# A change to a kernel

A Trainium2 kernel in raw Bass. Each change is traced through the code before it is run; then its result is given, and at the end why.

## The inputs

From the reference program:

~~~python
kernel_name = 'mk_decoder_preln_d4_seqx_r8_1f1ff6'
~~~

The reference program's inputs, by name, type and shape:

~~~text
x: float32 [8, 256, 128]
ctx_1024: float32 [8, 512, 128]
mask_BxSxS2_ik1: int32 [8, 256, 512]
mask_SxS2_ik0: int32 [256, 512]
L0_attn_wq: float32 [128, 1024]
L0_attn_wk_down: float32 [128, 64]
L0_attn_wv_down: float32 [128, 64]
L0_attn_wk_up: float32 [32, 128]
L0_attn_wv_up: float32 [32, 128]
L0_attn_wo: float32 [1024, 128]
L0_xattn_w_q: float32 [128, 128]
L0_xattn_w_k: float32 [128, 128]
L0_xattn_w_v: float32 [128, 128]
L0_xattn_w_o: float32 [128, 128]
L0_ffn_gate_w: float32 [16, 128]
L0_ffn_w1: float32 [16, 128, 512]
L0_ffn_w2: float32 [16, 512, 128]
L1_attn_Wq: float32 [8, 128, 16]
L1_attn_bq: float32 [8, 16]
L1_attn_Wk: float32 [8, 128, 16]
L1_attn_bk: float32 [8, 16]
L1_attn_Wv: float32 [8, 128, 16]
L1_attn_bv: float32 [8, 16]
L1_attn_Wc2q: float32 [8, 16, 8]
L1_attn_bc2q: float32 [8, 8]
L1_attn_Wo: float32 [128, 128]
L1_attn_bo: float32 [128]
L1_attn_g1: float32 [128]
L1_attn_beta1: float32 [128]
L1_attn_g2: float32 [128]
L1_attn_beta2: float32 [128]
L1_attn_W1: float32 [128, 512]
L1_attn_b1: float32 [512]
L1_attn_Wm: float32 [512, 8]
L1_attn_bm: float32 [8]
L1_attn_Wqo: float32 [8, 512]
L1_attn_bqo: float32 [512]
L1_attn_W2: float32 [512, 128]
L1_attn_b2: float32 [128]
L1_xattn_Wq: float32 [128, 128]
L1_xattn_bq: float32 [128]
L1_xattn_Wk: float32 [128, 128]
L1_xattn_bk: float32 [128]
L1_xattn_Wv: float32 [128, 128]
L1_xattn_bv: float32 [128]
L1_xattn_Wo: float32 [128, 128]
L1_xattn_bo: float32 [128]
L1_ffn_gate_query: float32 [16, 128]
L1_ffn_log_temp: float32 []
L1_ffn_w1: float32 [16, 128, 512]
L1_ffn_b1: float32 [16, 512]
L1_ffn_w2: float32 [16, 512, 128]
L1_ffn_b2: float32 [16, 128]
L2_attn_Wq: float32 [128, 1024]
L2_attn_Wkv: float32 [128, 512]
L2_attn_Wo: float32 [1024, 128]
L2_attn_bo: float32 [128]
L2_xattn_Wq: float32 [128, 128]
L2_xattn_bq: float32 [128]
L2_xattn_Wk: float32 [128, 128]
L2_xattn_bk: float32 [128]
L2_xattn_Wv: float32 [128, 128]
L2_xattn_bv: float32 [128]
L2_ffn_gate_w: float32 [8, 128]
L2_ffn_expert_gate: float32 [8, 352, 128]
L2_ffn_expert_up: float32 [8, 352, 128]
L2_ffn_expert_down: float32 [8, 128, 352]
L2_ffn_shared_gate: float32 [352, 128]
L2_ffn_shared_up: float32 [352, 128]
L2_ffn_shared_down: float32 [128, 352]
L3_attn_Wa: float32 [3072, 128]
L3_attn_Wout_w: float32 [128, 1024]
L3_attn_Wout_b: float32 [128]
L3_xattn_Wq: float32 [128, 128]
L3_xattn_bq: float32 [128]
L3_xattn_Wk: float32 [128, 128]
L3_xattn_bk: float32 [128]
L3_xattn_Wv: float32 [128, 128]
L3_xattn_bv: float32 [128]
L3_xattn_Wo: float32 [128, 128]
L3_xattn_bo: float32 [128]
L3_ffn_router_w: float32 [32, 128]
L3_ffn_router_b: float32 [32]
L3_ffn_weights1: float32 [32, 128, 32]
L3_ffn_bias1: float32 [32, 32]
L3_ffn_weights2: float32 [32, 32, 128]
L3_ffn_bias2: float32 [32, 128]
~~~

## The kernel

This version passes the check below. Parts that the changes do not touch are left out, as marked.

~~~python
import concourse.bass as bass
from concourse import mybir
from concourse.alu_op_type import AluOpType as ALU
from contextlib import ExitStack
import numpy as np
F32 = mybir.dt.float32
BF16 = mybir.dt.bfloat16
I32 = mybir.dt.int32
U32 = mybir.dt.uint32
ACT = mybir.ActivationFunctionType
AX = mybir.AxisListType.X
P = 128
B = 8
S = 256
QT = S // P
# ... lines 16 to 21 stand in the diff
MASKED = -1e30
class Step:
    def __init__(self, sem, per_pass):
        self.sem, self.per_pass = sem, per_pass
    def after(self, b, k):
        return b * self.per_pass + (k + 1)
def wait_step(eng, step, b, k):
    eng.wait_ge(step.sem, step.after(b, k))
class Semaphores:
    def __init__(self, nc, ctx, prefix):
        self.nc, self.ctx, self.prefix, self.used, self.steps = nc, ctx, prefix, [], []
    def __call__(self, name):
        self.used.append(self.ctx.enter_context(self.nc.semaphore(self.prefix + name)))
        return self.used[-1]
    def step(self, name, per_pass):
        self.steps.append(Step(self(name), per_pass))
        return self.steps[-1]
    def start(self, eng):
        for step in self.steps:
            eng.sem_inc(step.sem, 1)
# ... lines 42 to 54 left out
def attention(nc, x_sb, const, w, cfg):
    H, hd, nkeys = cfg["heads"], cfg["hd"], cfg["nkeys"]
    causal, cross, rope = cfg.get("causal"), cfg.get("cross"), cfg.get("rope")
    masked, latent = cfg.get("masked"), cfg.get("latent")
    mask_each = cfg.get("mask_each")
    masked = masked or mask_each
# ... lines 61 to 67 left out
    small = hd < 32
    gh = 4 if small else hpc
    groups = H // gh
    hpu = 1 if nkeys == KX else 2
    units = H // hpu
# ... lines 73 to 79 left out
    with ExitStack() as ctx:
        sb = lambda n, s, d=F32: ctx.enter_context(nc.sbuf_tensor(cfg["name"] + n, s, d))
        ps = lambda n, s, d=F32: ctx.enter_context(nc.psum_tensor(cfg["name"] + n, s, d))
        sem = Semaphores(nc, ctx, cfg["name"])
# ... lines 84 to 92 left out
        if latent:
            k_up = sb("k_up", [64, nkc, P])
            v_up = sb("v_up", [64, vcols])
            lat = sb("lat", [64, 2, S])
# ... lines 97 to 106 left out
        if mask_each:
            row_max = sb("row_max", [P, QT])
            some = sb("some", [P, QT])
            some_diag = sb("some_diag", [P, QT, P], BF16)
            some_row = sb("some_row", [P, S])
# ... lines 112 to 116 left out
        xT = sb("xT", [P, S])
        src = sb("src", [P, KX]) if cross else xT
        if small:
            whole = {"q": sb("q_whole", [P, S]), "k": sb("k_whole", [P, nkeys])}
            rest = {"q": sb("q_rest", [P, S]), "k": sb("k_rest", [P, nkeys])}
# ... lines 122 to 127 stand in the diff
            qm = sb("qm", [P, 2, H, S])
            kT = sb("kT", [P, 2, nkc, nkeys])
        v = sb("v", [P, 2, nkt, H, 32]) if small else sb("v", [P, 2, nkt, vcols])
# ... lines 131 to 145 stand in the diff
            items += [("some", 0, "act")]
# ... lines 147 to 150 left out
        else:
            for c in range(nqc):
# ... lines 153 to 182 stand in the diff
        qm_done = sem.step("qm_done", H)
        if small:
            q_split = sem.step("q_split", 4)
# ... lines 186 to 198 stand in the diff
        per_sum = 2 if small else 1
        sum_steps = sem.step("sum_steps", per_sum * groups)
        o_done = sem.step("o_done", groups)
        y_full = sem.step("y_full", 1)
        x_done = sem.step("x_done", QT * (2 if out_bias else 1))
# ... lines 204 to 211 left out
            loads += [(b_o[:], w["b_o"].broadcast_to([P, P]))]
# ... lines 213 to 260 stand in the diff
            eng.tensor_tensor(part[:, 0, :], x[:], zero, ALU.add).then_inc(steps.sem, 1)
            wait_step(eng, steps, b, 1)
            eng.tensor_tensor(r[:], x[:], part[:, 0, :], ALU.subtract).then_inc(steps.sem, 1)
            wait_step(eng, steps, b, 2)
            eng.tensor_tensor(part[:, 1, :], r[:], zero, ALU.add).then_inc(steps.sem, 1)
            wait_step(eng, steps, b, 3)
            eng.tensor_tensor(part[:, 2, :], r[:], part[:, 1, :], ALU.subtract).then_inc(steps.sem, 1)
        with nc.Block() as block:
            @block.sync
            def _(sp):
# ... lines 271 to 273 left out
                if masked and not mask_each:
                    sp.dma_start(mask_in[:, 0, :], w["mask_q"]).then_inc(mask_loaded, 16)
                    sp.wait_ge(mask_made, 1)
# ... lines 277 to 285 stand in the diff
                            wait_step(sp, mask_steps, b, 0)
                            sp.dma_start(mask_in[:], w["masks"][bass.ds(b, 1)].rearrange("a p m k -> p (a m) k")).then_inc(
                                masks_in.sem, 16)
                    if kind == "split":
                        wait_step(sp, q_split, b, 4)
                        sp.dma_start(q_dram[0:3].rearrange("i p k -> p i k"), parts["q"][:]).then_inc(q_stored.sem, 16)
                        sp.dma_start(q_dram[3:5].rearrange("i p k -> p i k"), parts["q"][:, 0:2, :]).then_inc(
# ... lines 293 to 308 stand in the diff
            def _(pool):
                pool.memset(m_rows[:], 0.0).then_inc(ready, 1)
                pool.memset(mparts[:], 0.0).then_inc(ready, 1)
                if small:
# ... lines 313 to 318 stand in the diff
                if rope:
                    pool.wait_ge(weights, nloads)
                def step(kind, k, b, par):
                    if kind == "ln":
                        wait_step(pool, ln_done, b, QT * 2 + 1)
# ... lines 324 to 337 stand in the diff
                            out = qm[r, par, cfg["pairs"][items[k][1]][j], :] if is_q else kT[r, par, items[k][1], :]
                            pool.tensor_tensor(out, turned[r, k % 2, 0, :], turned[r, k % 2, 1, :],
                                               ALU.add).then_inc((qm_done if is_q else k_turned).sem, 1)
                passes(pool, step)
            @block.vector
            def _(dve):
                dve.wait_ge(ready, n_ready)
# ... lines 345 to 353 left out
                def step(kind, k, b, par):
                    if kind == "ln":
# ... lines 356 to 360 left out
                            dve.bn_aggr(mean_var[:, t, :], stats[:, t, :]).then_inc(ln_done.sem, 1)
# ... lines 362 to 368 stand in the diff
                        if mask_each:
# ... lines 370 to 375 left out
                            dve.tensor_reduce(row_max[:], mask_q[:], AX, ALU.max).then_inc(mask_steps.sem, 1)
                            wait_step(dve, mask_steps, b, 3)
                            dve.tensor_scalar(some[:], row_max[:], 0.5 * MASKED_FINITE, None, ALU.is_gt).then_inc(mask_steps.sem, 1)
                            wait_step(dve, mask_steps, b, 4)
                            for t in range(QT):
# ... lines 381 to 400 stand in the diff
                            elif kind == "q":
                                wait_step(dve, k_turned, b, 0)
                            elif a >= 2:
                                wait_step(dve, k_turned, b, 2 * (a - 1))
# ... lines 405 to 411 stand in the diff
                                if not small:
                                    last = dve.tensor_tensor(v[:, par, t, :], bank[:, t * P:(t + 1) * P], b_v[:], ALU.add)
                                    continue
# ... lines 415 to 451 stand in the diff
                            dve.memset(fill[:], 0.0)
# ... lines 453 to 457 left out
                        wait_step(dve, sum_steps, b, per_sum * (g + 1))
# ... lines 459 to 465 stand in the diff
                                              outputs(groups, par)[:, 0, t * P:(t + 1) * P].rearrange("p (a k) -> p a k", a=1),
                                              ALU.add).then_inc(x_done.sem, 1)
                        if out_bias:
                            wait_step(dve, x_done, b, QT)
                            for t in range(QT):
                                dve.tensor_tensor(x_sb[:, bass.ds(b * QT + t, 1), :], x_sb[:, bass.ds(b * QT + t, 1), :],
                                                  b_o[:].rearrange("p (a k) -> p a k", a=1), ALU.add).then_inc(x_done.sem, 1)
                passes(dve, step)
            @block.scalar
# ... lines 475 to 500 stand in the diff
                            if hpc == 1:
                                last = act.activation(qm[:, par, a, :], bank[:, 0:S], ACT.Copy)
                            else:
# ... lines 504 to 510 stand in the diff
                            elif a == 0 and mask_each:
                                two_back(act, t_full, b)
# ... lines 513 to 530 stand in the diff
# ... lines 531 to 534 left out
# ... lines 535 to 540 stand in the diff
                pe.wait_ge(ready, n_ready)
# ... lines 542 to 544 left out
                def step(kind, k, b, par):
# ... lines 546 to 556 stand in the diff
                                last = pe.transpose(bank[:, t * P:(t + 1) * P], xn[:, t, :], const["ident"][:])
                        elif kind == "some":
                            wait_step(pe, mask_steps, b, mask_steps.per_pass)
                            for t in range(QT):
# ... lines 561 to 571 stand in the diff
                                last = pe.matmul(bank[:, S:2 * S], w_qr[:, a * P:(a + 1) * P], xT[:], start=True, stop=True)
                        elif kind == "k":
# ... lines 574 to 580 stand in the diff
# ... lines 581 to 583 left out
                        elif kind == "v":
                            width = min(BANK, vcols)
                            for j in range(BANK // width):
# ... lines 587 to 592 left out
                                else:
# ... lines 594 to 614 stand in the diff
                                seen_keys = P * (t + 1) if causal else nkeys
# ... lines 616 to 620 left out
# ... lines 621 to 631 stand in the diff
                            wait_step(pe, exp_done, b, 0)
                        for j in range(hpu):
                            h = u * hpu + j
                            for col, t, q0, nq in pieces:
# ... lines 636 to 645 stand in the diff
                                    last = pe.matmul(out[:, 0:P], const["ident_bf"][:], const["causal_k"][:], start=False,
                                                     stop=True, skip_group_check=True)
                        last.then_inc(t_full.sem, 1)
# ... lines 649 to 655 stand in the diff
                        for i, (col, t, q0, nq) in enumerate(pieces):
# ... lines 657 to 678 left out
                    if kind == "project":
                        wait_step(pe, o_done, b, groups)
# ... lines 681 to 689 left out
def normalize_all(nc, x_sb, xn, xT, const, name, to_dram=None):
    with ExitStack() as ctx:
        sb = lambda n, s, d=F32: ctx.enter_context(nc.sbuf_tensor(name + n, s, d))
        sem = Semaphores(nc, ctx, name)
# ... lines 694 to 740 left out
def ffn_argmax_experts(nc, x_sb, const, w, cfg):
# ... lines 742 to 746 left out
    with ExitStack() as ctx:
        sb = lambda n, s, d=F32: ctx.enter_context(nc.sbuf_tensor(cfg["name"] + n, s, d))
        sem = Semaphores(nc, ctx, cfg["name"])
        xn = sb("xn", [P, NT, P])
        xT = sb("xT", [P, NT * P])
# ... lines 752 to 766 left out
        ps = ctx.enter_context(nc.psum_tensor(cfg["name"] + "ps", [P, 8, BANK], F32))
# ... lines 768 to 772 left out
        t_full, x_done = sem.step("t_full", 1), sem.step("x_done", 1)
# ... lines 774 to 868 left out
def ffn_dense_experts(nc, x_sb, const, w, cfg):
# ... lines 870 to 874 left out
    with ExitStack() as ctx:
        sb = lambda n, s, d=F32: ctx.enter_context(nc.sbuf_tensor(cfg["name"] + n, s, d))
        sem = Semaphores(nc, ctx, cfg["name"])
        xn = sb("xn", [P, NT, P])
        xT = sb("xT", [P, NT * P])
# ... lines 880 to 896 left out
        ps = ctx.enter_context(nc.psum_tensor(cfg["name"] + "ps", [P, 8, BANK], F32))
# ... lines 898 to 905 left out
        t_full, x_done = sem.step("t_full", 1), sem.step("x_done", 1)
# ... lines 907 to 1040 left out
def ffn_capacity_experts(nc, x_sb, const, w, cfg):
# ... lines 1042 to 1046 left out
    PT = PLACES // P
    with ExitStack() as ctx:
        sb = lambda n, s, d=F32: ctx.enter_context(nc.sbuf_tensor(cfg["name"] + n, s, d))
        sem = Semaphores(nc, ctx, cfg["name"])
        xn = sb("xn", [P, NT, P])
        xT = sb("xT", [P, NT * P])
# ... lines 1053 to 1056 left out
        small = sb("small", [P, 6, NT])
# ... lines 1058 to 1063 left out
        zeros = sb("zeros", [P, PT, P])
# ... lines 1065 to 1068 left out
        back = sb("back", [P, NT, P])
        slot_dram = nc.dram_tensor(cfg["name"] + "slot_dram", (PLACES, P), F32, kind="Internal").ap()
        y_dram = nc.dram_tensor(cfg["name"] + "y_dram", (PLACES, P), F32, kind="Internal").ap()
        ps = ctx.enter_context(nc.psum_tensor(cfg["name"] + "ps", [P, 8, BANK], F32))
# ... lines 1073 to 1081 left out
        x_done = sem("x_done")
# ... lines 1083 to 1228 left out
        sb = lambda n, s, d=F32: ctx.enter_context(nc.sbuf_tensor(cfg["name"] + n, s, d))
        sem = Semaphores(nc, ctx, cfg["name"])
        xn = sb("xn", [P, NT, P])
        xT = sb("xT", [P, NT * P])
# ... lines 1233 to 1258 left out
        ps = ctx.enter_context(nc.psum_tensor(cfg["name"] + "ps", [P, 8, BANK], F32))
# ... lines 1260 to 1439 left out
def attention_fidelity(nc, x_sb, y_all, const, w, name):
    H, HD, NQ = 8, 16, 8
# ... lines 1442 to 1444 left out
        sb = lambda n, s, d=F32: ctx.enter_context(nc.sbuf_tensor(name + n, s, d))
        sem = Semaphores(nc, ctx, name)
# ... lines 1447 to 1454 left out
        xn, xT = sb("xn", [P, QT, P]), sb("xT", [P, S])
# ... lines 1456 to 1467 left out
        mx, negm = sb("mx", [P, H, QT]), sb("negm", [P, H, QT])
# ... lines 1469 to 1472 left out
        ps = ctx.enter_context(nc.psum_tensor(name + "ps", [P, 8, BANK], F32))
        loaded, ready = sem("loaded"), sem("ready")
        ln_done, ln_pool = sem.step("ln_done", 3 * QT + 1), sem.step("ln_pool", 1)
        made = sem.step("made", 6)
        copied = sem.step("copied", 6)
        v_out, c_steps, normed = sem.step("v_out", 1), sem.step("c_steps", 4), sem.step("normed", 1)
        masked = sem.step("masked", 2 * H)
# ... lines 1480 to 1485 left out
        sum_steps, o_done = sem.step("sum_steps", 4), sem.step("o_done", 2)
# ... lines 1487 to 1698 left out
def fidelity_tail(nc, x_sb, y_all, const, w, name):
    FF, NQ = 512, 8
# ... lines 1701 to 1703 left out
        sb = lambda n, s, d=F32: ctx.enter_context(nc.sbuf_tensor(name + n, s, d))
        sem = Semaphores(nc, ctx, name)
# ... lines 1706 to 1715 left out
        qmT, turns, whole = sb("qmT", [NQ, BANK]), sb("turns", [NQ, BANK]), sb("whole", [NQ, BANK])
        folded, neg = sb("folded", [NQ, BANK]), sb("neg", [NQ, BANK])
        tanh, cosine, qeT = sb("tanh", [NQ, BANK]), sb("cosine", [NQ, BANK]), sb("qeT", [NQ, BANK])
        quarter = sb("quarter", [NQ, 1])
        ffT = sb("ffT", [P, BANK])
        ps = ctx.enter_context(nc.psum_tensor(name + "ps", [P, 8, BANK], F32))
# ... lines 1722 to 1725 left out
        f_full, f_out, t_full, y_done = sem.step("f_full", 1), sem.step("f_out", 1), sem.step("t_full", 1), sem.step("y_done", 1)
# ... lines 1727 to 1820 left out
        sem = Semaphores(nc, ctx, name)
# ... lines 1822 to 1836 left out
    const = {n: ctx.enter_context(nc.sbuf_tensor("const_" + n, list(a.shape), BF16 if n in BF16_CONSTS else F32))
             for n, a in const_in.items()}
    with ExitStack() as own:
        sem = Semaphores(nc, own, "start_")
# ... lines 1841 to 1855 left out
def decoder(nc, x, out, const_in, layers):
    steps = {"L0f": ffn_capacity_experts, "L1f": ffn_choosing_experts, "L2f": ffn_dense_experts, "L3f": ffn_argmax_experts,
             "L1a": attention_fidelity_layer}
    with ExitStack() as ctx:
        x_sb = ctx.enter_context(nc.sbuf_tensor("x_sb", [P, NT, P], F32))
        const = load_constants(nc, ctx, x_sb, x, const_in)
# ... lines 1862 to 1867 left out
        with nc.semaphore("stored") as stored, nc.Block() as block:
# ... lines 1869 to 1941 left out
    order=[h for p in pairs for h in p]
    half=lambda a: np.concatenate([a[...,32:],a[...,:32]],-1)
# ... lines 1944 to 2004 left out
        return nc.dram_tensor(name, arrays[name].shape, mybir.dt.from_np(arrays[name].dtype), kind="ExternalInput").ap()
# ... lines 2006 to 2017 left out
~~~

## The check

Each version is built for the chip and then run in the instruction-level simulator with its race detector on. The run must end, and the outputs must be finite and agree with the reference within bounds. A version can fail by a data race, a semaphore race, a deadlock, NaN or inf, wrong values, a read of memory that it has not written, or a refusal by the build. The simulator fills memory that was never written with NaN and refuses most reads of bytes that still belong to an earlier tile. The race detector takes semaphore waits and drains, with what follows from them, as order. Queue order serves between TensorE's matmuls and transposes, except in the row-tile case below; on another engine it does not order a compute instruction's write after an earlier compute instruction's read, whatever the distance. It also counts as data races, when nothing orders them, two engines on one PSUM bank and 32-partition quadrant, reads included; two matmuls from different row tiles of one tiling mode into one bank and quadrant; and two Pool instructions in which different Q7 cores both read or both write the same 16 partitions, the cores being counted from each operand's start partition. A wait on an engine's compute instruction covers its earlier compute instructions. Most reads of SBUF or PSUM bytes last written under another tensor's name are refused, padding included.

## Change 1, to the kernel above

~~~diff
--- before.py
+++ after.py
@@ -16,6 +16,10 @@
 NT = B * QT
 KX = 512
 EPS = 1e-5
+QUARTER = 4
+MAX_ROW = 96
+M_LATER = 2
+M1_AT = 1
 RING = 8
 BANK = 512
 MASKED_FINITE = -1e9
@@ -122,6 +126,8 @@
             parts = {"q": sb("q_parts", [P, 3, S], BF16), "k": sb("k_parts", [P, 3, nkeys], BF16)}
             q_dram = nc.dram_tensor(cfg["name"] + "q_dram", [5, P, S], BF16)
             k_dram = nc.dram_tensor(cfg["name"] + "k_dram", [3, P, nkeys], BF16)
+            zeros = nc.dram_tensor(cfg["name"] + "zeros", [3, H, S], BF16)
+            m_dram = nc.dram_tensor(cfg["name"] + "m_dram", [2, 3, H, S], BF16)
             q_stack = sb("q_stack", [P, 2, H, S], BF16)
             k_stack = sb("k_stack", [P, 2, H, nkeys], BF16)
         else:
@@ -131,15 +137,16 @@
         mx = sb("mx", [P, QT, H])
         mrest = sb("mrest", [P, 2, QT, H])
         mparts = sb("mparts", [P, QT, 8, 16], BF16)
-        m_rows = sb("m_rows", [P, 2, S], BF16)
+        m_rows = sb("m_rows", [P, 2, 2, S], BF16)
         p_ring = sb("p_ring", [P, RING, 2 * BANK])
         sums = sb("sums", [P, 2, S])
         oT = sb("oT", [P, groups, S])
-        ps_ring = ps("ps_ring", [P, 2, BANK])
+        banks = 3 if small else 2
+        ps_ring = ps("ps_ring", [P, banks, BANK])
         ps_t = ps("ps_t", [P, 2, 2 * BANK])
-        ps_o = ps("ps_o", [P, 2, 2, S])
+        ps_o = ps("ps_o", [P, 4 - banks, 2, S])
         weights = sem("weights")
-        n_ready = 5 if small else 3
+        n_ready = 6 if small else 3
         ready = sem("ready")
         items = [("x", None, "act")]
         if mask_each:
@@ -153,30 +160,33 @@
                 items += [("q", c, "dve" if rope or mask_each else "act")]
         for c in range(nkc):
             items += [("k", c, "dve" if rope else "act")]
+        early = len(items) if small else 0
         vblk = max(1, nkt * vcols // BANK)
         for c in range(vblk):
             items += [("v", c, "dve" if qk_bias else "act")]
         first_s = len(items)
+        halves = 2 if H > 1 else 1
+        half_of = lambda h: h // (H // halves)
         for h in range(H):
             if hpu == 2:
                 items += [("s", (h, None), "dve")]
             else:
                 items += [("s", (h, 0), "dve"), ("s", (h, 1), "dve")]
-        items += [("m", None, "dve")]
-        n_act = sum(i[2] == "act" for i in items)
-        n_dve = sum(i[2] == "dve" for i in items)
-        ring_full = sem.step("ring_full", len(items))
-        act_took = sem.step("act_took", n_act)
-        dve_took = sem.step("dve_took", n_dve)
-        took = {"act": act_took, "dve": dve_took}
-        order = {}
-        seen = {"act": 0, "dve": 0}
-        for n, it in enumerate(items):
-            seen[it[2]] += 1
-            order[n] = seen[it[2]]
-        last_of = {}
-        for n, it in enumerate(items):
-            last_of[it[0]] = (it[2], order[n])
+            if (h + 1) % (H // halves) == 0:
+                items += [("m", half_of(h), "dve")]
+        stage = [0 if n < early else 2 if it[0] == "m" else 1 for n, it in enumerate(items)]
+        full = [sem.step(f"full_{st}_", max(1, stage.count(st))) for st in (0, 1, 2)]
+        took = {(who, st): sem.step(f"{who}_took_{st}_", max(1, sum(i[2] == who and stage[n] == st for n, i in enumerate(items))))
+                for who in ("act", "dve") for st in (0, 1, 2)}
+        def item(kind, which=0):
+            return [n for n, i in enumerate(items) if i[0] == kind][which]
+        def made(eng, b, n):
+            wait_step(eng, full[stage[n]], b, sum(stage[m] == stage[n] for m in range(n + 1)))
+        def taken(eng, b, n):
+            key = (items[n][2], stage[n])
+            wait_step(eng, took[key], b, sum((items[m][2], stage[m]) == key for m in range(n + 1)))
+        def took_sem(n):
+            return took[items[n][2], stage[n]].sem
         src_loaded = sem.step("src_loaded", 16)
         ln_done = sem.step("ln_done", 3 * QT + 1)
         ln_pool = sem.step("ln_pool", 1)
@@ -186,13 +196,15 @@
             k_split = sem.step("k_split", 4)
             q_stored = sem.step("q_stored", 32)
             k_stored = sem.step("k_stored", 16)
-            q_stacked = sem.step("q_stacked", 48)
-            k_stacked = sem.step("k_stacked", 48)
+            zeros_stored = sem("zeros_stored")
+            m_stored = [sem.step(f"m_stored_{j}_", 16) for j in range(halves)]
+            m_stacked = [sem.step(f"m_stacked_{j}_", 16) for j in range(halves)]
+            stacked = [sem.step(f"stacked_{j}_", 7 * 16) for j in range(H // QUARTER)]
         k_turned = sem.step("k_turned", 2 * nkc)
         v_added = sem.step("v_added", nkt)
         masks_in = sem.step("masks_in", 16)
         mask_steps = sem.step("mask_steps", 4 + QT)
-        m_steps = sem.step("m_steps", 5)
+        m_steps = sem.step("m_steps", 5 * halves)
         t_full = sem.step("t_full", units)
         exp_done = sem.step("exp_done", units)
         pv_done = sem.step("pv_done", groups)
@@ -213,48 +225,86 @@
         nloads = 16 * len(loads)
         mask_loaded = sem("mask_loaded")
         mask_made = sem("mask_made")
-        def ring(n, par):
-            return ps_ring[:, (par * len(items) + n) % 2, :]
         def outputs(g, par):
-            return ps_o[:, (par * (groups + 1) + g) % 2]
+            return ps_o[:, 0 if small else (par * (groups + 1) + g) % 2]
         def two_back(eng, step, b):
             if not (isinstance(b, int) and b == 0):
                 wait_step(eng, step, b - 1, 0)
-        front = [("ln", 0)]
+        ahead, front = [], []
+        (ahead if small else front).append(("ln", 0))
         for n, it in enumerate(items):
-            if n == first_s and small:
-                front.append(("split", 0))
+            if n == early and small:
+                ahead.append(("split", 0))
             if it[0] == "m":
-                front.append(("negate", 0))
-            front.append(("item", n))
-        rear, g = [], 0
-        for u in range(units + 3):
+                front.append(("negate", it[1]))
+            (ahead if n < early else front).append(("item", n))
+        m_first = front.index(("item", item("m")))
+        if halves == 2:
+            front.remove(("item", item("m", 1)))
+            front.insert(m_first + M_LATER, front.pop(m_first))
+        rear, g, unread = [], 0, []
+        for u in range(units + 4):
             if u < units:
                 rear.append(("scores", u))
             if u == 1:
                 rear.append(("project", 0))
+            if u == 2:
+                rear.append(("add", 0))
+            rear += [("outputs", k) for k in unread]
+            unread = []
             while g < groups and last_unit(g) + 2 <= u:
                 rear.append(("values", g))
+                unread.append(g)
                 g += 1
-        both = []
+        head = 10 if small else 0
+        both = [(kind, k, 1) for kind, k in front[:head]]
+        front = front[head:]
+        after_scores = {0: 0, 2: 1, 3: 2, 4: 3, 5: 4}
+        stack_after = {9: (0,), 10: (1,), 12: (2,), 15: (3,)}
         for i, (kind, k) in enumerate(rear):
-            both.append((kind, k, -1 if kind == "project" else 0))
+            both.append((kind, k, -1 if kind in ("project", "add") else 0))
+            if halves == 2 and i == M1_AT:
+                both.append(("item", item("m", 1), 0))
             places = max(1, len(rear) * 9 // 10)
             both += [(f[0], f[1], 1) for j, f in enumerate(front) if min(j * places // len(front), len(rear) - 1) == i]
+            if small and kind == "scores":
+                if k in after_scores:
+                    both.append(ahead[after_scores[k]] + (2,))
+                both += [("stack", j, 2) for j in stack_after.get(k, ())]
+        furthest = 2 if small else 1
+        rounds = (B - 1 - furthest) // 2
+        order = [(k, off) for kind, k, off in both if kind == "item"]
+        bank_of, before = {}, {}
+        for pos, (n, off) in enumerate(order):
+            bank_of[n] = pos % banks
+            earlier = [q for q in range(pos) if q % banks == pos % banks]
+            wrap = [q for q in range(len(order)) if q % banks == pos % banks]
+            if earlier:
+                before[n] = (order[earlier[-1]][0], off - order[earlier[-1]][1])
+            else:
+                before[n] = (order[wrap[-1]][0], off + 1 - order[wrap[-1]][1])
+        def previous(n, b):
+            last_n, back = before[n]
+            steps = 0
+            while isinstance(b, int) and not 0 <= b - back < B:
+                last_n, back = before[last_n][0], back + before[last_n][1]
+                steps += 1
+                if steps > 2 * len(items):
+                    return None, 0
+            return last_n, back
         def passes(eng, emit):
-            for kind, k in front:
-                emit(kind, k, 0, 0)
-            for kind, k, off in both:
-                if off >= 0:
-                    emit(kind, k, off, off)
-            with eng.Fori(0, (B - 2) // 2) as i:
+            def straight(seq):
+                for kind, k, off in both:
+                    if 0 <= seq + off < B:
+                        emit(kind, k, seq + off, (seq + off) % 2)
+            for seq in range(-furthest, 1):
+                straight(seq)
+            with eng.Fori(0, rounds) as i:
                 for c in (1, 2):
                     for kind, k, off in both:
                         emit(kind, k, i * 2 + (c + off), (c + off) % 2)
-            for kind, k, off in both:
-                if off <= 0:
-                    emit(kind, k, B - 1 + off, (B - 1 + off) % 2)
-            emit("project", 0, B - 1, (B - 1) % 2)
+            for seq in range(2 * rounds + 1, B + 1):
+                straight(seq)
         def split(eng, name, steps, b):
             x, r, part = whole[name], rest[name], parts[name]
             zero = const["zero"][:].broadcast_to(list(x.shape))
@@ -277,9 +327,11 @@
                     sp.dma_start(mask_in[:, 0, :], w["mask_k"]).then_inc(mask_loaded, 16)
                 if small:
                     sp.wait_ge(ready, n_ready)
+                    sp.dma_start(zeros[:], q_stack[MAX_ROW:MAX_ROW + 3, 0]).then_inc(zeros_stored, 16)
                 def step(kind, k, b, par):
                     if kind == "ln" and cross:
-                        wait_step(sp, took[last_of["v"][0]], b, 0)
+                        if not (isinstance(b, int) and b == 0):
+                            taken(sp, b - 1, item("v", -1))
                         sp.dma_start(src[:], w["ctxT"][bass.ds(b, 1)].rearrange("a p k -> p (a k)")).then_inc(
                             src_loaded.sem, 16)
                         if mask_each:
@@ -293,16 +345,15 @@
                             q_stored.sem, 16)
                         wait_step(sp, k_split, b, 4)
                         sp.dma_start(k_dram[:].rearrange("i p k -> p i k"), parts["k"][:]).then_inc(k_stored.sem, 16)
-                        wait_step(sp, q_stored, b, 32)
-                        for a in range(3):
-                            sp.dma_start(q_stack[24 * a:24 * a + 24, par],
-                                         q_dram[a:a + 3].rearrange("i (d h) k -> (i d) h k", h=H)
-                                         ).then_inc(q_stacked.sem, 16)
-                        wait_step(sp, k_stored, b, 16)
-                        for a in range(3):
-                            sp.dma_start(k_stack[24 * a:24 * a + 24, par],
-                                         k_dram[:].rearrange("i (d h) k -> (i d) h k", h=H)
-                                         ).then_inc(k_stacked.sem, 16)
+                    if kind == "item" and small and items[k][0] == "m":
+                        half = items[k][1]
+                        heads = slice(H // halves * half, H // halves * (half + 1))
+                        taken(sp, b, k)
+                        sp.dma_start(m_dram[half].rearrange("i h k -> (i h) k"), m_rows[0:3 * H, half, 0]).then_inc(
+                            m_stored[half].sem, 16)
+                        wait_step(sp, m_stored[half], b, 16)
+                        sp.dma_start(q_stack[MAX_ROW:MAX_ROW + 3, par, heads], m_dram[half][:, heads]).then_inc(
+                            m_stacked[half].sem, 16)
                 if cross:
                     passes(sp, step)
             @block.gpsimd
@@ -313,6 +364,8 @@
                     pool.memset(v[:], 1.0).then_inc(ready, 1)
                     pool.memset(q_stack[:], 0.0).then_inc(ready, 1)
                     pool.memset(k_stack[:], 0.0).then_inc(ready, 1)
+                    pool.wait_ge(ready, 5)
+                    pool.memset(k_stack[MAX_ROW:], 1.0).then_inc(ready, 1)
                 else:
                     pool.memset(qm[:], 0.0).then_inc(ready, 1)
                 pool.wait_ge(ready, n_ready)
@@ -324,14 +377,14 @@
                         pool.tensor_tensor(rstd[:], mean_var[:, :, 1], const["minus_half"][:, 0:QT],
                                            ALU.pow).then_inc(ln_pool.sem, 1)
                     if kind == "split":
-                        wait_step(pool, act_took, b, order[[i[0] for i in items].index("k")])
-                        wait_step(pool, k_stored, b, 0)
-                        two_back(pool, t_full, b)
+                        taken(pool, b, item("k"))
+                        for quarter in stacked:
+                            wait_step(pool, quarter, b, 0)
                         split(pool, "k", k_split, b)
                     if kind == "item" and rope and items[k][0] in "qk":
                         if k == 1:
                             two_back(pool, t_full, b)
-                        wait_step(pool, dve_took, b, order[k])
+                        taken(pool, b, k)
                         for j in range(2):
                             r = slice(64 * j, 64 * j + 64)
                             is_q = items[k][0] == "q"
@@ -362,7 +415,7 @@
                         wait_step(dve, ln_done, b, 2 * QT)
                         dve.tensor_scalar(mean_var[:, :, 1], mean_var[:, :, 1], EPS, None, ALU.add).then_inc(ln_done.sem, 1)
                         wait_step(dve, ln_pool, b, 1)
-                        wait_step(dve, ring_full, b, 0)
+                        wait_step(dve, full[stage[0]], b, 0)
                         for t in range(QT):
                             dve.tensor_scalar(xn[:, t, :], x_sb[:, bass.ds(b * QT + t, 1), :], mean_var[:, t, 0:1],
                                               rstd[:, t:t + 1], ALU.subtract, ALU.mult).then_inc(ln_done.sem, 1)
@@ -381,20 +434,20 @@
                                 dve.tensor_scalar(some_diag[:, t, :], const["ident_bf"][:], some[:, t:t + 1], None,
                                                   ALU.mult).then_inc(mask_steps.sem, 1)
                     if kind == "split":
-                        wait_step(dve, act_took, b, order[[i[0] for i in items].index("q8")])
-                        wait_step(dve, q_stored, b, 0)
-                        two_back(dve, t_full, b)
+                        taken(dve, b, item("q8"))
+                        for quarter in stacked:
+                            wait_step(dve, quarter, b, 0)
                         split(dve, "q", q_split, b)
                     if kind == "item" and items[k][2] == "dve":
                         n, it = k, items[k]
                         kind, a = it[0], it[1]
-                        bank = ring(n, par)
-                        wait_step(dve, ring_full, b, n + 1)
+                        bank = ps_ring[:, bank_of[n], :]
+                        made(dve, b, n)
                         if kind == "q" and mask_each:
-                            wait_step(dve, act_took, b, 2)
+                            taken(dve, b, item("some"))
                             two_back(dve, t_full, b)
                             dve.scalar_tensor_tensor(qm[:, par, 0, :], bank[:, 0:S], b_q[:], some_row[:], ALU.add,
-                                                     ALU.mult).then_inc(dve_took.sem, 1)
+                                                     ALU.mult).then_inc(took_sem(n), 1)
                         elif kind in ("q", "k"):
                             if kind == "q" and a >= 2:
                                 wait_step(dve, qm_done, b, 2 * (a - 1))
@@ -405,7 +458,7 @@
                             else:
                                 wait_step(dve, qm_done, b, 2 * (nqc - 1 + a))
                             dve.tensor_tensor(turned[:, n % 2], bank.rearrange("p (a s) -> p a s", a=2), cos_sin[:],
-                                              ALU.mult).then_inc(dve_took.sem, 1)
+                                              ALU.mult).then_inc(took_sem(n), 1)
                         elif kind == "v":
                             two_back(dve, pv_done, b)
                             for t in range(nkt):
@@ -415,37 +468,45 @@
                                 last = dve.tensor_tensor(v[:, par, t, :, 0:hd],
                                                          bank[:, t * P:(t + 1) * P].rearrange("p (h d) -> p h d", h=H),
                                                          b_v[:].rearrange("p (h d) -> p h d", h=H), ALU.add)
-                            last.then_inc(dve_took.sem, 1)
+                            last.then_inc(took_sem(n), 1)
                         elif kind == "m":
-                            two_back(dve, t_full, b)
-                            dve.tensor_copy(m_rows[:, par, :], bank.bitcast(BF16)[:, 0:S]).then_inc(dve_took.sem, 1)
+                            if small:
+                                wait_step(dve, m_stored[a], b, 0)
+                            else:
+                                two_back(dve, t_full, b)
+                            dve.tensor_copy(m_rows[:, a, 0 if small else par, :], bank.bitcast(BF16)[:, 0:S]).then_inc(took_sem(n), 1)
                         else:
                             h, qt = a
                             if n <= first_s + 1:
                                 wait_step(dve, m_steps, b, 0)
                             if qt is not None:
-                                dve.tensor_reduce(mx[:, qt, h:h + 1], bank, AX, ALU.max).then_inc(dve_took.sem, 1)
+                                dve.tensor_reduce(mx[:, qt, h:h + 1], bank, AX, ALU.max).then_inc(took_sem(n), 1)
                             elif causal:
                                 dve.tensor_reduce(mx[:, 0, h:h + 1], bank[:, 0:P], AX, ALU.max)
                                 dve.tensor_reduce(mx[:, 1, h:h + 1], bank[:, S:2 * S], AX, ALU.max).then_inc(
-                                    dve_took.sem, 1)
+                                    took_sem(n), 1)
                             else:
                                 dve.tensor_reduce(mx[:, :, h], bank.rearrange("p (q k) -> p q k", q=QT), AX,
-                                                  ALU.max).then_inc(dve_took.sem, 1)
+                                                  ALU.max).then_inc(took_sem(n), 1)
                     if kind == "negate":
-                        wait_step(dve, dve_took, b, n_dve - 1)
-                        wait_step(dve, ring_full, b, 0)
-                        dve.tensor_scalar(mparts[:, :, 0, 0:H], mx[:], -1.0, None, ALU.mult).then_inc(m_steps.sem, 1)
-                        wait_step(dve, m_steps, b, 1)
-                        dve.scalar_tensor_tensor(mrest[:, 0], mx[:], -1.0, mparts[:, :, 0, 0:H], ALU.mult,
+                        half = k
+                        hs = slice(H // halves * half, H // halves * (half + 1))
+                        taken(dve, b, item("m", half) - 1)
+                        if half == 0:
+                            wait_step(dve, full[2], b, 0)
+                        else:
+                            made(dve, b, item("m", 0))
+                        dve.tensor_scalar(mparts[:, :, 0, hs], mx[:, :, hs], -1.0, None, ALU.mult).then_inc(m_steps.sem, 1)
+                        wait_step(dve, m_steps, b, 5 * half + 1)
+                        dve.scalar_tensor_tensor(mrest[:, 0, :, hs], mx[:, :, hs], -1.0, mparts[:, :, 0, hs], ALU.mult,
                                                  ALU.subtract).then_inc(m_steps.sem, 1)
-                        wait_step(dve, m_steps, b, 2)
-                        dve.tensor_copy(mparts[:, :, 1, 0:H], mrest[:, 0]).then_inc(m_steps.sem, 1)
-                        wait_step(dve, m_steps, b, 3)
-                        dve.tensor_tensor(mrest[:, 1], mrest[:, 0], mparts[:, :, 1, 0:H], ALU.subtract).then_inc(m_steps.sem, 1)
-                        wait_step(dve, m_steps, b, 4)
-                        dve.tensor_copy(mparts[:, :, 2, 0:H], mrest[:, 1]).then_inc(m_steps.sem, 1)
-                    if kind == "values":
+                        wait_step(dve, m_steps, b, 5 * half + 2)
+                        dve.tensor_copy(mparts[:, :, 1, hs], mrest[:, 0, :, hs]).then_inc(m_steps.sem, 1)
+                        wait_step(dve, m_steps, b, 5 * half + 3)
+                        dve.tensor_tensor(mrest[:, 1, :, hs], mrest[:, 0, :, hs], mparts[:, :, 1, hs], ALU.subtract).then_inc(m_steps.sem, 1)
+                        wait_step(dve, m_steps, b, 5 * half + 4)
+                        dve.tensor_copy(mparts[:, :, 2, hs], mrest[:, 1, :, hs]).then_inc(m_steps.sem, 1)
+                    if kind == "outputs":
                         g, o = k, outputs(k, par)
                         wait_step(dve, pv_done, b, g + 1)
                         if small:
@@ -459,7 +520,7 @@
                         if g == 0:
                             wait_step(dve, y_full, b, 0)
                         dve.tensor_tensor(oT[:, g, :], o[:, 0, :], sums[:, g % 2, :], ALU.mult).then_inc(o_done.sem, 1)
-                    if kind == "project":
+                    if kind == "add":
                         wait_step(dve, y_full, b, 1)
                         for t in range(QT):
                             dve.tensor_tensor(x_sb[:, bass.ds(b * QT + t, 1), :], x_sb[:, bass.ds(b * QT + t, 1), :],
@@ -475,26 +536,28 @@
             def _(act):
                 act.wait_ge(ready, n_ready)
                 act.wait_ge(weights, nloads)
+                if small:
+                    act.wait_ge(zeros_stored, 16)
                 def step(kind, k, b, par):
                     if kind == "item" and items[k][2] == "act":
                         n, it = k, items[k]
                         kind, a = it[0], it[1]
-                        bank = ring(n, par)
-                        wait_step(act, ring_full, b, n + 1)
+                        bank = ps_ring[:, bank_of[n], :]
+                        made(act, b, n)
                         if kind == "x":
-                            act.activation(xT[:], bank[:, 0:S], ACT.Copy).then_inc(act_took.sem, 1)
+                            act.activation(xT[:], bank[:, 0:S], ACT.Copy).then_inc(took_sem(n), 1)
                         elif kind == "some":
-                            act.activation(some_row[:], bank[:, 0:S], ACT.Copy).then_inc(act_took.sem, 1)
+                            act.activation(some_row[:], bank[:, 0:S], ACT.Copy).then_inc(took_sem(n), 1)
                         elif kind == "lat":
                             act.activation(lat[:], bank[0:64, :].rearrange("p (a s) -> p a s", a=2),
-                                           ACT.Copy).then_inc(act_took.sem, 1)
+                                           ACT.Copy).then_inc(took_sem(n), 1)
                         elif kind == "q8":
                             wait_step(act, q_split, b, 0)
                             if qk_bias:
                                 act.activation(whole["q"][:], bank[:, 0:S], ACT.Identity, bias=b_q[:]).then_inc(
-                                    act_took.sem, 1)
+                                    took_sem(n), 1)
                             else:
-                                act.activation(whole["q"][:], bank[:, 0:S], ACT.Copy).then_inc(act_took.sem, 1)
+                                act.activation(whole["q"][:], bank[:, 0:S], ACT.Copy).then_inc(took_sem(n), 1)
                         elif kind == "q":
                             if a == 0:
                                 two_back(act, t_full, b)
@@ -504,7 +567,7 @@
                                 for j in range(2):
                                     r = slice(64 * j, 64 * j + 64)
                                     last = act.activation(qm[r, par, cfg["pairs"][a][j], :], bank[r, 0:S], ACT.Copy)
-                            last.then_inc(act_took.sem, 1)
+                            last.then_inc(took_sem(n), 1)
                         elif kind == "k":
                             if small:
                                 wait_step(act, k_split, b, 0)
@@ -513,18 +576,18 @@
                             k_out = whole["k"][:] if small else kT[:, par, a, :]
                             if qk_bias:
                                 act.activation(k_out, bank[:, 0:nkeys], ACT.Identity, bias=b_k[:]).then_inc(
-                                    act_took.sem, 1)
+                                    took_sem(n), 1)
                             else:
-                                act.activation(k_out, bank[:, 0:nkeys], ACT.Copy).then_inc(act_took.sem, 1)
+                                act.activation(k_out, bank[:, 0:nkeys], ACT.Copy).then_inc(took_sem(n), 1)
                         elif kind == "v":
                             if a == 0:
                                 two_back(act, pv_done, b)
                             if small:
                                 act.activation(v[:, par, :, :, 0:hd], bank.rearrange("p (t h d) -> p t h d", t=nkt, h=H),
-                                               ACT.Copy).then_inc(act_took.sem, 1)
+                                               ACT.Copy).then_inc(took_sem(n), 1)
                             else:
                                 act.activation(v[:, par].rearrange("p t c -> p (t c)")[:, a * BANK:(a + 1) * BANK], bank,
-                                               ACT.Copy).then_inc(act_took.sem, 1)
+                                               ACT.Copy).then_inc(took_sem(n), 1)
                     if kind == "scores":
                         u = k
                         wait_step(act, t_full, b, u + 1)
@@ -535,6 +598,19 @@
                         pt = ps_t[:, u % 2, :].rearrange("p (h c) -> p h c", h=hpu)[:, :, 0:used]
                         pr = p_ring[:, u % RING, :].rearrange("p (h c) -> p h c", h=hpu)[:, :, 0:used]
                         act.activation(pr, pt, ACT.Exp, scale=scale).then_inc(exp_done.sem, 1)
+                    if kind == "stack":
+                        heads = slice(QUARTER * k, QUARTER * (k + 1))
+                        act.dma_start(q_stack[MAX_ROW:MAX_ROW + 3, par, heads], zeros[:, heads]).then_inc(stacked[k].sem, 16)
+                        wait_step(act, q_stored, b, 32)
+                        for a in range(3):
+                            act.dma_start(q_stack[24 * a:24 * a + 24, par, heads],
+                                          q_dram[a:a + 3].rearrange("i (d h) k -> (i d) h k", h=H)[:, heads]
+                                          ).then_inc(stacked[k].sem, 16)
+                        wait_step(act, k_stored, b, 16)
+                        for a in range(3):
+                            act.dma_start(k_stack[24 * a:24 * a + 24, par, heads],
+                                          k_dram[:].rearrange("i (d h) k -> (i d) h k", h=H)[:, heads]
+                                          ).then_inc(stacked[k].sem, 16)
                 passes(act, step)
             @block.tensor
             def _(pe):
@@ -546,11 +622,10 @@
                     if kind == "item":
                         n, it = k, items[k]
                         kind, a = it[0], it[1]
-                        if n >= 2:
-                            wait_step(pe, took[items[n - 2][2]], b, order[n - 2])
-                        else:
-                            wait_step(pe, dve_took, b, 0)
-                        bank = ring(n, par)
+                        last_n, back = previous(n, b)
+                        if last_n is not None:
+                            taken(pe, b - back, last_n)
+                        bank = ps_ring[:, bank_of[n], :]
                         if kind == "x":
                             wait_step(pe, ln_done, b, 3 * QT + 1)
                             for t in range(QT):
@@ -561,11 +636,11 @@
                                 last = pe.matmul(bank[:, t * P:(t + 1) * P], const["ones_bf"][:], some_diag[:, t, :],
                                                  start=True, stop=True)
                         elif kind == "lat":
-                            wait_step(pe, act_took, b, 1)
+                            taken(pe, b, item("x"))
                             pe.matmul(bank[0:64, 0:S], w_k[:], xT[:], start=True, stop=True)
                             last = pe.matmul(bank[0:64, S:2 * S], w_v[:], xT[:], start=True, stop=True)
                         elif kind in ("q", "q8"):
-                            wait_step(pe, act_took, b, 1)
+                            taken(pe, b, item("x"))
                             a = a or 0
                             last = pe.matmul(bank[:, 0:S], w_q[:, a * P:(a + 1) * P], xT[:], start=True, stop=True)
                             if rope:
@@ -574,7 +649,7 @@
                             if cross:
                                 wait_step(pe, src_loaded, b, 16)
                             if latent:
-                                wait_step(pe, act_took, b, 2)
+                                taken(pe, b, item("lat"))
                                 last = pe.matmul(bank[:, 0:S], k_up[:, a, :], lat[:, 0, :], start=True, stop=True)
                             else:
                                 last = pe.matmul(bank[:, 0:nkeys], w_k[:, a * P:(a + 1) * P], src[:], start=True, stop=True)
@@ -594,21 +669,21 @@
                                     last = pe.matmul(out, src[:, t * P:(t + 1) * P], w_v[:, c0:c0 + width], start=True,
                                                      stop=True)
                         elif kind == "m":
-                            wait_step(pe, m_steps, b, 5)
+                            wait_step(pe, m_steps, b, 5 * (a + 1))
                             for t in range(QT):
                                 last = pe.transpose(bank.bitcast(BF16)[:, t * P:(t + 1) * P],
                                                     mparts[:, t, :, :].rearrange("p a h -> p (a h)"), const["ident_bf"][:])
                         else:
                             h, qt = a
                             if n == first_s:
-                                if n_act:
-                                    wait_step(pe, act_took, b, n_act)
+                                late = [m for m in range(n) if items[m][2] == "act" and stage[m] == 1]
+                                if late:
+                                    taken(pe, b, late[-1])
                                 if rope:
                                     wait_step(pe, k_turned, b, 2 * nkc)
                                     wait_step(pe, qm_done, b, H)
-                            if small and n == first_s:
-                                wait_step(pe, k_stacked, b, 48)
-                                wait_step(pe, q_stacked, b, 48)
+                            if small and h % QUARTER == 0 and qt == 0:
+                                wait_step(pe, stacked[h // QUARTER], b, 7 * 16)
                             queries = q_stack[:, par, h, :] if small else qm[:, par, h, :]
                             keys = k_stack[:, par, h, :] if small else kT[:, par, cfg["kchunk"](h), :]
                             for t in ([qt] if qt is not None else range(QT)):
@@ -621,11 +696,15 @@
                                 if causal:
                                     last = pe.matmul(out[:, seen_keys - P:seen_keys], const["ident_bf"][:],
                                                      const["causal_q"][:], start=False, stop=True, skip_group_check=True)
-                        last.then_inc(ring_full.sem, 1)
+                        last.then_inc(full[stage[n]].sem, 1)
                     if kind == "scores":
                         u = k
-                        if u == 0:
-                            wait_step(pe, dve_took, b, n_dve)
+                        if u % (units // halves) == 0:
+                            half = u // (units // halves)
+                            if small:
+                                wait_step(pe, m_stacked[half], b, 16)
+                            else:
+                                taken(pe, b, item("m", half))
                         if u >= 2:
                             wait_step(pe, exp_done, b, u - 1)
                         else:
@@ -636,10 +715,12 @@
                                 out = ps_t[:, u % 2, j * hcols + col:j * hcols + col + nq]
                                 queries = q_stack[:, par, h, :] if small else qm[:, par, h, :]
                                 keys = k_stack[:, par, h, :] if small else kT[:, par, cfg["kchunk"](h), :]
-                                pe.matmul(out, keys[:, t * P:(t + 1) * P], queries[:, q0:q0 + nq], start=True, stop=False)
+                                last = pe.matmul(out, keys[:, t * P:(t + 1) * P], queries[:, q0:q0 + nq], start=True,
+                                          stop=small and not masked)
                                 diag = causal
-                                last = pe.matmul(out, const["max_rows"][:, h, :], m_rows[:, par, q0:q0 + nq], start=False,
-                                                 stop=not masked)
+                                if not small:
+                                    last = pe.matmul(out, const["max_rows"][:, h, :], m_rows[:, half_of(h), par, q0:q0 + nq],
+                                                     start=False, stop=not masked)
                                 if masked:
                                     last = pe.matmul(out, const["ident_bf"][:], mask_k[:, par if mask_each else 0, t, q0:q0 + nq], start=False, stop=True)
                                 if diag:
@@ -649,7 +730,9 @@
                     if kind == "values":
                         g = k
                         wait_step(pe, exp_done, b, last_unit(g) + 1)
-                        if g == 1:
+                        if small:
+                            wait_step(pe, x_done if g == 0 else o_done, b, g)
+                        elif g == 1:
                             wait_step(pe, x_done, b, 0)
                         else:
                             wait_step(pe, o_done, b, max(0, g - 1))
~~~

### Trace

1. Hunks in order.
- Constants `QUARTER`, `MAX_ROW`, `M_LATER`, `M1_AT`.
- DRAM `zeros` and `m_dram`; `m_rows` gains an axis (+1 KiB); `ps_ring` gets 3 banks and `ps_o` 1 when `small`; `n_ready` 6.
- `items` get two "m" halves; the semaphores `full` and `took` are split by stage; helpers `made`, `taken`.
- `m_stored`, `m_stacked`, `stacked` replace `q_stacked`/`k_stacked`; `m_steps` is `5 * halves`.
- The schedule is rebuilt: `ahead` (offset 2), `head`, `m` of half 1 at offset 0, "values"/"outputs" and "project"/"add" split, `previous`, `passes`.
- SP: zeros store, m store and m stack. Pool: ones in `k_stack[96:]`. DVE: split negate. ACT: "stack" DMAs. PE: new waits, max rows folded into the score matmul.

2. Shapes for `small`. `"i (d h) k -> (i d) h k"` with 24 rows from 3 planes gives d=8 and H=16. `ps_ring` 3 + `ps_t` 4 + `ps_o` 1 = 8 banks, which fits. The scores use rows 0..71 as before, and rows 96..98 hold -max parts against ones. Rows 99..127 are ones in `k_stack` against zeros in `q_stack`. `m_rows` rows are a*16+h, so `m_rows[0:3 * H, half, 0]` is 48 rows in `(i h)` order, matching `m_dram[half]`. The algebra agrees with the old `max_rows` matmul.

3. Initial fills. The Pool increments `ready` for m_rows, mparts, v, q_stack, k_stack: 5. It waits for 5 and fills `k_stack[MAX_ROW:]`: 6 = `n_ready`. The wait orders the two Pool writes. SP stores zeros after 6, and ACT waits `zeros_stored` 16 before any stack. All read bytes are written.

4. Small schedule by hand (16 units, 4 groups). `rear`: s0, s1, project, s2, add, s3, s4, s5(7), values0(8), s6(9), outputs0(10), s7, s8(12), s9(13), values1(14), s10(15), outputs1(16), s11, s12(18), s13, values2(20), s14, outputs2(22), s15(23), values3(24), outputs3(25): 26 entries. `front` holds v, 16 s, negate0, s(8,0), s(8,1), m0, 14 s, negate1: 36. Ten go to the head; 26 remain with `places` 23. negate0 (j=7) falls after rear 6, m0 (j=10) after 8, negate1 (j=25) after 22; m1 is after rear 1, offset 0.

5. Does the stage counting hold when offsets mix? Stage 0 (x, q8, k) is all offset 2, stage 1 (v, s) all offset 1. Stage 2 runs m1(b) at rear 1, then m0(b+1) at rear 8, so its order is m0(b), m1(b), m0(b+1). The counts in `made` and `taken` follow emission order. Closed.

6. Ring banks. There are 38 items on 3 banks, not a multiple. `bank_of` is fixed by position and the wrap is computed: position 0 follows position 36, both bank 0, with `off + 1 - order[wrap[-1]][1]`. Out-of-range batches are skipped farther back by `previous`. Inside the loop seq is 1..4 and offsets 0..2, so referenced batches stay in 0..7. The outer passes run seq -2..0 and 5..8; offset -1 at seq 8 emits project and add for batch 7.

7. Can a stack DMA overwrite operands still read? Stack(b+2) uses the parity of batch b. Quarter 0 follows scores 9, where ACT has waited `t_full` 10; quarters 1, 2, 3 follow scores 10, 12, 15, past heads 7, 11, 15. PE reads are over.

8. Can increments of two batches mix on `stacked[k]`? The zeros DMA of batch b+1 is issued before the `q_stored` wait. In that pass PE must already have waited `stacked[k]` of b. s(0,0) and s(4,0) are in the head; s(8,0) is after rear 7, before scores 12; s(12,0) is j=17, 391//26=15, before scores 15. ACT's `t_full` wait covers these PE waits. Closed on all four.

9. Reuse of `parts`, `q_dram`, `k_dram`. DVE and Pool split wait all quarters of the previous batch; six of the seven DMAs per quarter were issued after the `q_stored`/`k_stored` waits. The Trainium skill's DMA page takes the full completion count as the sign that data landed, and every wait here is for the full 112 or 16.

10. Max rows. SP waits `taken` of m, stores, waits `m_stored`, then writes `q_stack[96:99]`. Do s reads of those heads still run? DVE negated only after `taken(... item("m", half) - 1)`, so PE had read them. Is `m_dram[half]` free? PE waits `m_stacked[0]` of b-1 at scores 0, before m0(b), and `m_stacked[1]` at scores 8 of the earlier pass, before m1(b). `m_rows` is guarded by `m_stored[a]` on DVE. Closed.

11. `mparts`. negate0(b) waits `full[2]` for m1(b-1), emitted at rear 1 in the same pass, before rear 6. negate1 waits `made(... m0)`. `mx` reuse waits `m_steps` of the previous batch, all 10. m0 transposes the other half's old columns too, but those are finite and PE's `m_steps` wait covers their writes.

12. The single `ps_o` bank. project(b-1) waits `o_done` for all groups; values0(b) waits `x_done` of b-1, raised at rear 4; values g waits `o_done` g, whose outputs are at 10, 16, 22 against values at 14, 20, 24. PE and DVE never meet in that bank and no wait points forward.

13. `src` and `xT`. SP waits `taken(sp, b - 1, item("v", -1))`; v(b-1) is in the head of the same pass, before ln(b) after scores 0. x(b) on PE follows the last matmuls on `xT`, and ACT writes after `made`.

14. Other layers: `ps_o` keeps two banks. With two groups per unit, outputs of the pair are emitted before the next pair's values, so `o_done` g-1 is behind. H=1 gives `halves` 1 and units 1 with 512 keys: legal. Is m1 early enough for scores `units // 2`? It sits after scores 1, so units of 4 or more work; units of 2 would make PE wait for an item it issues later, and units of 1 with H=2 would divide by zero. Head counts are in lines left out. `a >= 2` in the rope branch points to at least three query chunks of two heads there, so more than 4 heads; this stays a residue for the latent layer.

15. Weighing: no fault follows from the printed lines. The riskiest access is the zeros DMA of "stack", issued without a wait of its own; ACT's `wait_step(act, t_full, b, u + 1)` closes it, both for the bytes and for the semaphore. The remaining doubt is an unseen head count that breaks `M1_AT`. The forecast is that the version passes.

Verdict before the run: it passes the check (chance of passing: 80 in 100).

### Result

The version passed the check.

## Why change 1 passed

A near version deadlocked:

~~~text
DeadlockException: Deadlock detected!
simulate(): machine quiescent with 11 timeline(s) still parked — deadlock:
  Core 0: PE waits for SP, SP waits for DVE, DVE waits for PE.
  The program has branches, so an instruction said to be still to come may never run.
  Core 0: PE is stuck at I-10672 (Matmult, kernel.py:654): L1x_src_loaded (Sem119) is 17 and must be >= 33. SP I-8307 (DMACopy, kernel.py:334) would add 16, but SP is stuck at it; 4 more instructions would add to it.
[cut]
~~~

From that version to this one:

~~~diff
--- before.py
+++ after.py
@@ -331,5 +331,6 @@
                 def step(kind, k, b, par):
                     if kind == "ln" and cross:
-                        wait_step(sp, took[items[item("v")][2], 1], b, 0)
+                        if not (isinstance(b, int) and b == 0):
+                            taken(sp, b - 1, item("v", -1))
                         sp.dma_start(src[:], w["ctxT"][bass.ds(b, 1)].rearrange("a p k -> p (a k)")).then_inc(
                             src_loaded.sem, 16)
~~~

The easiest place to break is the context load for a cross layer. `ahead` now runs at offset 2, so `k` of the next batch is emitted among the `s` items of the current one, and `k` needs `src_loaded`. The line that keeps it right is `taken(sp, b - 1, item("v", -1))`: it waits only until the last `v`, the last reader of `src`, has been taken. `v(b-1)` is in the head of the same pass, ahead of `ln(b)`.

The near version waited `wait_step(sp, took[items[item("v")][2], 1], b, 0)`, that is, for every increment of that stage-1 counter through batch b-1. The message has SP stuck at that load and waiting for DVE, so in `L1x` `v` is a DVE item and shares the counter with the `s` items. With 16 heads and 512 keys that is 1 + 32 = 33 per batch: for b=1 the old target is 34, the new one 2.

In the pass at seq -1 only `v` and 16 `s` precede `k(1)`, so the counter can reach 18. PE stands at the matmul wanting `src_loaded` 33 = 1·16 + 17 while it is 17, DVE waits for PE's later `s` items, and SP waits for DVE. The deciding rule is that each engine works through its own instruction stream in order, so a wait must not need work placed behind it. The message confirms the cycle.

On a chip. No chip run of this version is shown, and a pass in the simulator leaves that open.

The trace in hindsight. The forecast was right. Step 13 decided it: `v(b-1)` "is in the head of the same pass, before ln(b)" is the very order that breaks the cycle, though the step did not count the shared counter and step 15 ranked the zeros DMA as riskier. Two steps need correction, though their conclusions stand. Step 8's reason, which step 15 repeats, fails in the pass at seq -1: no scores are emitted there, so ACT waits on no `t_full`. There `made` for `k(1)` covers quarter 0, since PE issues `k(1)` after `s(0,0)`, and the `q_stored` wait in quarter 0's stack covers the other three, since DVE's split of batch 1 first waits for every `stacked` count of batch 0. Step 9's "112 or 16" leaves out `q_stored`, which is waited for at 32, its own full count. The recounts hold: 26 entries in `rear`, 36 in `front`, `places` 23, 38 ring items, loop seq 1..4. Step 14 rested on left-out lines for the head counts; the pass settles that no layer run here meets the `M1_AT` or divide-by-zero case. It says nothing about other head counts.

To carry over. When part of a batch's work is moved ahead of another batch's, recheck every wait for a whole pass of a shared counter: it must not count items that the waiting chain's own engine emits later. Wait for the last real reader instead.
